# A change to a kernel

A Trainium2 kernel in raw Bass. Each change is traced through the code before it is run; then its result is given, and at the end why.

## The inputs

From the reference program:

~~~python
kernel_name = 'mk_vit_tower_cls_d1_tok_img256_r4_722f26'
~~~

The reference program's inputs, by name, type and shape:

~~~text
x: float32 [4, 64, 128, 64]
cls_tok: float32 [1, 1, 64]
L0_tok_W: float32 [64, 1152]
L0_attn_Wq: float32 [64, 64]
L0_attn_bq: float32 [64]
L0_attn_Wk: float32 [64, 64]
L0_attn_bk: float32 [64]
L0_attn_Wv: float32 [64, 64]
L0_attn_bv: float32 [64]
L0_attn_beta: float32 [2]
L0_ffn_Wg: float32 [64, 8]
L0_ffn_bg: float32 [8]
L0_ffn_W1: float32 [8, 64, 256]
L0_ffn_b1: float32 [8, 256]
L0_ffn_W2: float32 [8, 256, 64]
L0_ffn_b2: float32 [8, 64]
~~~

## The kernel

This version passes the check below. Parts that the changes do not touch are left out, as marked.

~~~python
from contextlib import ExitStack
import numpy as np
import concourse.bass as bass
from concourse import mybir
F32 = mybir.dt.float32
F16 = mybir.dt.float16
ALU = mybir.AluOpType
ACT = mybir.ActivationFunctionType
AX_X = mybir.AxisListType.X
B, C, T, V = 4, 64, 128, 64
PATCH, STRIDE = 16, 8
NP = T // STRIDE
NBLK = NP + 1
NF = 2 * (PATCH // 2 + 1)
D = 64
SEQ = V * NP
TILES = SEQ // 128
ALL = B * TILES + 1
CLS = B * SEQ
COLS = CLS + B
E, H = 8, 256
HT = E * H // 128
EPS = 1e-5
WSCALE = 64.0
# ... lines 25 to 31 left out
def build(nc, x, cls_tok, wf, wqk, wv, beta, wg, bg, w1, b1, w2, b2,
          dft, ident, qtab, ktab, negmask, before, sel, out):
    ctx = ExitStack()
    with ctx:
        def sb(name, shape, dt=F32):
            return ctx.enter_context(nc.sbuf_tensor(name, shape, dt))
        def sem(name):
            return ctx.enter_context(nc.semaphore(name))
# ... lines 40 to 43 left out
        AD, AE = ALL * D, ALL * E * E
        P32 = later(4 * SEQ, 2 * SEQ).rearrange("p (r n) -> p r n", r=2)
        Phi, Plo = (later(2 * SEQ * k, 2 * SEQ).bitcast(F16).rearrange("p (r n) -> p r n", r=4) for k in range(2))
        hid = later(0, 4 * SEQ).rearrange("p (r n) -> p r n", r=4)
        wspread = later(4 * SEQ, 2 * SEQ).rearrange("p (r n) -> p r n", r=2)
        own = 6 * SEQ
        normed2 = later(own, AD).rearrange("p (t d) -> p t d", d=D)
# ... lines 51 to 53 left out
        esum = later(own + 2 * AD + 2 * AE, SEQ)
        eterm = later(own + 2 * AD + 2 * AE + SEQ, SEQ)
        ident32 = sb("ident32", [128, 128])
        ident16 = sb("ident16", [128, 128], F16)
        wf_sb = sb("wf_sb", [OG * NF, OGROUPS, 128])
        dft_sb = sb("dft_sb", [OG * NF, OG * PATCH])
        G = sb("G", [128, 4, 2, 64])
# ... lines 61 to 66 stand in the diff
        squares = sb("squares", [128, TILES, D])
        normed = sb("normed", [128, TILES, 2, D])
        stats = sb("stats", [128, 5, TILES])
        half = sb("half", [128, TILES])
        xT = sb("xT", [D + 1, SEQ])
        QA = sb("QA", [128, COLS], F16)
# ... lines 73 to 78 stand in the diff
        Vh = sb("Vh", [128, B * TILES, D + 1], F16)
        Vl = sb("Vl", [128, B * TILES, D + 1], F16)
        Vc = sb("Vc", [1, D + 1])
        Pc = sb("Pc", [1, SEQ])
        Pz32 = sb("Pz32", [128, B * TILES])
        Pzh = sb("Pzh", [128, B * 33], F16)
        Pzl = sb("Pzl", [128, B * 33], F16)
        Pzc = sb("Pzc", [1, B])
        mpart = sb("mpart", [128, TILES, 3])
        mneg = sb("mneg", [128, TILES], F16)
# ... lines 89 to 95 stand in the diff
        w2_sb = sb("w2_sb", [128, HT, D])
        b1_sb = sb("b1_sb", [128, HT])
        wT = w1f[:, :].bitcast(F16)
        b2f = sb("b2f", [128, D])
        B2A = sb("B2A", [128, D], F16)
        B2B = sb("B2B", [128, D], F16)
        sel_sb = sb("sel_sb", [128, E // 2, 128], F16)
        wgf = sb("wgf", [128, E])
        GA = sb("GA", [128, E], F16)
        GB = sb("GB", [128, E], F16)
        bg_sb = sb("bg_sb", [128, E])
        before_sb = sb("before_sb", [128, E * E])
        logits = sb("logits", [128, ALL, E])
        rank = sb("rank", [128, ALL, E])
        top = sb("top", [128, ALL])
# ... lines 111 to 117 left out
        ps = ctx.enter_context(nc.psum_tensor("ps", [128, 8, 512], F32))
        def banks(first, count=1):
            return ps[:, first:first + count, :].rearrange("p b n -> p (b n)")
# ... lines 121 to 131 left out
        ones_set = sem("ones_set")
# ... lines 133 to 143 left out
        tok_done = sem("tok_done")
# ... lines 145 to 171 left out
        plo_done = sem("plo_done")
        hi_used = sem("hi_used")
# ... lines 174 to 180 stand in the diff
        cq_scored = sem("cq_scored")
        cq_exp = sem("cq_exp")
# ... lines 183 to 200 left out
        wT_hi = sem("wT_hi")
        wT_lo = sem("wT_lo")
# ... lines 203 to 208 stand in the diff
        term_ready = sem("term_ready")
        sum_ready = sem("sum_ready")
# ... lines 211 to 217 left out
        PART_RING, P_RING, SCORE_RING = 4, 2, 2
# ... lines 219 to 221 left out
        PAIRS = E // 2
# ... lines 223 to 233 left out
        N2 = B + 1
        LAST_SIDE = ("class scores", "T0", "T1", "T2", "G0", "class sums")
        FIRST_SIDE = ("W0", "T3", "W1", "G1", "hidden", "W2", "W3", "W4")
        EARLY = {2: "T4"}
        def tile_at(x):
            return 2 * (2 * (x // 4) + x % 2) + x % 4 // 2
# ... lines 240 to 245 left out
        def _(sp):
            for b in range(B):
# ... lines 248 to 253 left out
                if b >= 1:
                    sp.wait_ge(x_landed[b - 1], 64)
                    sp.sem_inc(x_ready, 1)
            sp.wait_ge(x_landed[B - 1], 64)
            sp.sem_inc(x_ready, 1)
            for b in range(B):
                sp.dma_start(KA[64:128, b * SEQ:(b + 1) * SEQ], ktab[:, 0:SEQ]).then_inc(ktab_landed, 16)
            sp.dma_start(KA[64:128, CLS:COLS], ktab[:, SEQ:SEQ + B]).then_inc(ktab_landed, 16)
# ... lines 262 to 264 left out
            sp.dma_start(w2_sb[:, :, :], w2.rearrange("e (j p) d -> p (e j) d", p=128)).then_inc(ffn_w_landed, 16)
# ... lines 266 to 274 left out
            with sp.Fori(0, B) as b:
                sp.wait_ge(tokens_done, b + 1)
                sp.dma_start(out[bass.ds(b, 1), 1:SEQ + 1, :].rearrange("a (i p) d -> p (a i) d", p=128),
                             h_tok[:, bass.ds(b * TILES, TILES), :]).then_inc(stored, 16)
            sp.wait_ge(stored, 16 * (B + 1))
        @block.scalar
        def _(act):
# ... lines 282 to 291 left out
            def square(k, rows, tiles):
                act.wait_ge(ln_centred, k + 1)
                nc.scalar.activation(squares[0:rows, 0:tiles, :], centred[0:rows, 0:tiles, :], ACT.Square).then_inc(ln_squared, 1)
            def copy_parts(b, first):
                act.wait_ge(emb_done, b + 1)
                if not first:
                    act.wait_ge(tok_done, b)
                for a in range(2):
                    rows = slice(64 * a, 64 * a + 64)
                    by_patch = banks(0, 3)[rows, V * a:V * (a + NP)].rearrange("p (n v) -> p v n", v=V)
                    nc.scalar.activation(parts[rows, :].rearrange("p (v n) -> p v n", n=NP), by_patch, ACT.Copy).then_inc(parts_copied, 1)
            def project_hi(k, cols, n):
                act.wait_ge(qk_done, k + 1)
                nc.scalar.activation(QB[0:64, cols], banks(6, 2)[0:64, 0:n], ACT.Copy, scale=QSCALE).then_inc(q_hi, 1)
                nc.scalar.activation(KB[64:128, cols], banks(6, 2)[64:128, 0:n], ACT.Copy).then_inc(k_hi, 1)
            square(0, B, 1)
            copy_parts(0, True)
            project_hi(0, slice(CLS, COLS), B)
# ... lines 310 to 320 stand in the diff
            nc.scalar.activation(B2A[:, :], b2f[:, :], ACT.Copy).then_inc(b2_hi, 1)
            def row_of_maxima(b):
                for k in range(2):
                    act.wait_ge(side_full[k], side(b, 10, k))
                    nc.scalar.activation(QA[64:65, bass.ds(b * SEQ + 512 * k, 512)], ps[64:65, 6 + k, :],
                                         ACT.Copy).then_inc(side_free[k], 1)
            def exponentials(b, last=False):
                for t in range(TILES):
                    act.wait_ge(score_done, b * TILES + t + 1)
                    act.wait_ge(hi_used, b * TILES + t + 1)
                    nc.scalar.activation(Phi[:, t % PART_RING, :], banks(2 * (t % 2), 2), ACT.Exp).then_inc(phi_done, 1)
# ... lines 332 to 338 stand in the diff
                    if t == 1 and not (isinstance(b, int) and b == 0):
                        square(N2 + b - 1, 128, TILES)
                    if last and 1 <= t <= len(LAST_SIDE):
                        beside(LAST_SIDE[t - 1])
            def beside(what):
                if what == "class scores":
                    act.wait_ge(consts_set, 3)
                    act.wait_ge(cq_scored, 1)
                    nc.scalar.activation(Pz32[:, :], ps[:, 6, 0:B * TILES], ACT.Exp).then_inc(cq_exp, 1)
                    nc.scalar.activation(diagonal(Pzh), ps[:, 6, 0:B * TILES].rearrange("p (b t) -> p b t", b=B), ACT.Exp).then_inc(cq_exp, 1)
                    nc.scalar.activation(Pzc[:, :], ps[0:1, 6, B * TILES:B * TILES + B], ACT.Exp).then_inc(cq_exp, 1)
                elif what[0] == "T":
                    c = int(what[1])
                    act.wait_ge(n2_T, c + 1)
                    nc.scalar.activation(FA[0:64, tokens_of(c)], banks(6, 2)[0:64, 0:128 * tile_count(c)], ACT.Copy).then_inc(f_hi, 1)
                elif what == "G1":
                    gate_exponentials(1)
                elif what[0] == "W":
                    c = int(what[1])
                    act.wait_ge(wT_cleared, 1)
                    act.wait_ge(wT_done, c + 1)
                    nc.scalar.activation(wT[0:64, wT_cols(c)], banks(6, 2)[0:64, 0:wT_count(c)], ACT.Copy).then_inc(wT_hi, 1)
                elif what == "hidden":
                    act.wait_ge(hcls_biased, 1)
                    nc.scalar.activation(hcls[:, :, :], hcls[:, :, :], ACT.Gelu).then_inc(hcls_gelu, 1)
# ... lines 364 to 367 left out
            act.sem_inc(exp_done, SCORE_RING)
# ... lines 369 to 371 left out
            with act.Fori(1, B - 1) as b:
                exponentials(b)
                row_of_maxima(b + 1)
# ... lines 375 to 393 stand in the diff
                    if u % 2 == 1:
                        p = u // 2
# ... lines 396 to 412 stand in the diff
        def _(dve):
            nc.vector.memset(h_tok[:, B * TILES, :], 0.0).then_inc(clstok_cleared, 1)
# ... lines 415 to 417 left out
            nc.vector.tensor_tensor(fold[:, :], ident32[:, 0:D], ident32[:, D:2 * D], ALU.add).then_inc(ident16_set, 1)
            nc.vector.memset(xT[D:D + 1, :], 1.0).then_inc(ones_set, 1)
            nc.vector.memset(QA[64:96, :], 0.0).then_inc(ones_set, 1)
            nc.vector.memset(Vh[:, :, D:D + 1], 1.0).then_inc(ones_set, 1)
            nc.vector.memset(Vl[:, :, D:D + 1], 0.0).then_inc(ones_set, 1)
            nc.vector.memset(Vc[:, D:D + 1], 1.0).then_inc(ones_set, 1)
            dve.wait_ge(emb_w_summed, 1)
            for k in range(-(-OGROUPS // OBANK)):
                o = OG * OBANK * k
                m = min(OG * OBANK, 64 - o)
                for h in range(2):
                    rows = slice(64 * h, 64 * h + 64)
# ... lines 430 to 432 left out
            nc.vector.tensor_scalar(qtab_sb[96:128, :], qtab_sb[96:128, :], qcol[96:128, 0:1], None, ALU.mult).then_inc(qaug_scaled, 1)
# ... lines 434 to 436 left out
            nc.vector.scalar_tensor_tensor(QA[96:128, 0:SEQ], qhi[96:128, 0:SEQ], qcol[96:128, 1:2],
                                           qtab_sb[96:128, 0:SEQ], ALU.mult, ALU.add).then_inc(qaug_ready, 1)
            nc.vector.scalar_tensor_tensor(QA[96:128, CLS:COLS], qhi[96:128, SEQ:SEQ + B], qcol[96:128, 1:2],
                                           qtab_sb[96:128, SEQ:SEQ + B], ALU.mult, ALU.add).then_inc(qaug_ready, 1)
            dve.wait_ge(qaug_ready, 1)
            for b in range(1, B):
                nc.vector.tensor_copy(QA[96:128, b * SEQ:(b + 1) * SEQ], QA[96:128, 0:SEQ]).then_inc(qaug_ready, 1)
            def spread(a, shape):
                return a.unsqueeze(2).broadcast_to(shape)
            def norm_centre(k, src, rows, tiles):
                r, s = slice(0, rows), slice(0, tiles)
                nc.vector.tensor_reduce(stats[r, 0, s], src, AX_X, ALU.add).then_inc(ln_sum, 1)
                dve.wait_ge(ln_sum, k + 1)
                nc.vector.tensor_scalar(stats[r, 1, s], stats[r, 0, s], 1.0 / D, None, ALU.mult).then_inc(ln_mean, 1)
                dve.wait_ge(ln_mean, k + 1)
                nc.vector.tensor_tensor(centred[r, s, :], src, spread(stats[r, 1, s], [rows, tiles, D]), ALU.subtract).then_inc(ln_centred, 1)
            def norm_variance(k, rows, tiles):
                r, s = slice(0, rows), slice(0, tiles)
                dve.wait_ge(ln_squared, k + 1)
                nc.vector.tensor_reduce(stats[r, 2, s], squares[r, s, :], AX_X, ALU.add).then_inc(ln_sumsq, 1)
                dve.wait_ge(ln_sumsq, k + 1)
                nc.vector.tensor_scalar(stats[r, 3, s], stats[r, 2, s], 1.0 / D, EPS, ALU.mult, ALU.add).then_inc(ln_var, 1)
            def norm_scale(k, rows, tiles, to=None):
                r, s = slice(0, rows), slice(0, tiles)
                dve.wait_ge(ln_rstd, k + 1)
                nc.vector.tensor_tensor(normed[r, s, 0, :] if to is None else to, centred[r, s, :], spread(stats[r, 4, s], [rows, tiles, D]), ALU.mult).then_inc(ln_done, 1)
            def take_transposed(k, n):
                dve.wait_ge(norm_T, k + 1)
                nc.vector.tensor_copy(xT[0:D, 0:n], banks(4, 2)[0:D, 0:n]).then_inc(xT_copied, 1)
            def project_lo(k, cols, n):
                dve.wait_ge(q_hi, k + 1)
                nc.vector.tensor_copy(QA[0:64, cols], QB[0:64, cols]).then_inc(hi_again, 1)
                nc.vector.scalar_tensor_tensor(QB[64:128, cols], banks(6, 2)[0:64, 0:n], QSCALE, QB[0:64, cols],
                                               ALU.mult, ALU.subtract).then_inc(q_lo, 1)
                dve.wait_ge(k_hi, k + 1)
                nc.vector.tensor_copy(KA[0:64, cols], KB[64:128, cols]).then_inc(hi_again, 1)
                nc.vector.tensor_tensor(KB[0:64, cols], banks(6, 2)[64:128, 0:n], KB[64:128, cols], ALU.subtract).then_inc(k_lo, 1)
            def take_values(k, tiles):
                dve.wait_ge(v_done, k + 1)
                values = ps[:, 4, :].rearrange("p (t d) -> p t d", d=D)
                nc.vector.tensor_copy(Vh[:, tiles, 0:D], values).then_inc(v_hi, 1)
                dve.wait_ge(v_hi, k + 1)
                nc.vector.tensor_tensor(Vl[:, tiles, 0:D], values, Vh[:, tiles, 0:D], ALU.subtract).then_inc(v_copied, 1)
            def take_tokens(b):
                dve.wait_ge(tok_done, b + 1)
# ... lines 482 to 486 left out
            for free in (v_copied, q_lo, k_lo):
                dve.sem_inc(free, 1)
            dve.wait_ge(cls_landed, 16)
            norm_centre(0, h_tok[0:B, B * TILES:ALL, :], B, 1)
            norm_variance(0, B, 1)
            norm_scale(0, B, 1)
            take_transposed(0, B)
            project_lo(0, slice(CLS, COLS), B)
            dve.wait_ge(v_done, 1)
            nc.vector.tensor_copy(Vc[:, 0:D], ps[0:1, 4, 0:D]).then_inc(v_copied, 1)
            dve.sem_inc(v_hi, 1)
            take_tokens(0)
            norm_variance(1, 128, TILES)
# ... lines 500 to 510 stand in the diff
            def class_maxima(b):
                if not (isinstance(b, int) and b == 0):
# ... lines 513 to 519 left out
            def tile_maxima(b, first, last):
                for i in range(first, last):
# ... lines 522 to 524 left out
            def all_maxima(b):
# ... lines 526 to 528 left out
                nc.vector.tensor_reduce(QA[64:65, bass.ds(CLS + b, 1)], mcls[:, 0:3], AX_X, ALU.max, negate=True).then_inc(mcls_ready, 1)
            def second_centre(c):
                apart(dve)
                dve.wait_ge(attn_added, c + 2)
                norm_centre(N2 + c, h_tok[:, bass.ds(c * TILES, TILES), :], 128, TILES)
            def second_scale(c):
# ... lines 535 to 541 stand in the diff
                r = rden[:, :].rearrange("p (a i) -> p a i", a=2).unsqueeze(3).broadcast_to([128, 2, 4, D])
                nc.vector.tensor_tensor(attn[:, :, :].rearrange("p (a i) d -> p a i d", a=2), sums[:, :, :, 0:D], r, ALU.mult).then_inc(acc_free, 1)
            def norm_low(c):
                dve.wait_ge(f_hi, c + 1)
                nc.vector.tensor_tensor(FA[64:128, tokens_of(c)], banks(6, 2)[0:64, 0:128 * tile_count(c)],
                                        FA[0:64, tokens_of(c)], ALU.subtract).then_inc(f_lo, 1)
# ... lines 548 to 565 left out
            def gate_weights(q):
# ... lines 567 to 571 left out
                step(q, 9, nc.vector.tensor_reduce(csum[:, 0, s], chosen[:, s, :], AX_X, ALU.add))
                step(q, 10, nc.vector.reciprocal(csum[:, 1, s], csum[:, 0, s]))
                for g in range(2):
                    nc.vector.tensor_tensor(wcur[:, s, g, 0:E], chosen[:, s, :], csum[:, 1, s].unsqueeze(2).broadcast_to([128, n, E]),
                                            ALU.mult).then_inc(w_ready, 1)
            def weights_low(c):
                dve.wait_ge(wT_hi, c + 1)
                nc.vector.tensor_tensor(wT[32:32 + E, wT_cols(c)], banks(6, 2)[32:32 + E, 0:wT_count(c)],
                                        wT[32:32 + E, wT_cols(c)], ALU.subtract).then_inc(wT_lo, 1)
            dve.sem_inc(acc_free, 1)
# ... lines 582 to 584 left out
            dve.wait_ge(w1_hi, 2)
            nc.vector.scalar_tensor_tensor(WB[:, :], w1f[:, 0:E * H], WSCALE, WA[:, :], ALU.mult, ALU.subtract).then_inc(w1_lo, 1)
# ... lines 587 to 592 stand in the diff
            nc.vector.memset(wT[64:128, :], 0.0).then_inc(wT_cleared, 1)
            class_maxima(1)
# ... lines 595 to 597 left out
            with dve.Fori(1, B - 1) as b:
# ... lines 599 to 601 left out
                norm_variance(N2 + b - 1, 128, TILES)
# ... lines 603 to 611 left out
            nc.vector.tensor_tensor(diagonal(Pzl), Pz32[:, :].rearrange("p (b t) -> p b t", b=B), diagonal(Pzh), ALU.subtract).then_inc(cq_split, 1)
# ... lines 613 to 622 left out
            nc.vector.scalar_tensor_tensor(mine, ps[0:B, 7, 0:D], rcls[:, :], mine, ALU.mult, ALU.add).then_inc(cq_added, 1)
            normalise(B - 1)
            second_centre(B - 1)
            gate_weights(0)
            norm_variance(N2 + B - 1, 128, TILES)
# ... lines 628 to 635 stand in the diff
                dve.wait_ge(fold_done, b + 1)
                nc.vector.tensor_tensor(tokens, ps[:, 6, :].rearrange("p (t d) -> p t d", d=D), tokens, ALU.add).then_inc(tokens_done, 1)
            def beside(what):
                if what[0] == "T":
                    norm_low(int(what[1]))
                elif what == "G1":
                    gate_ranks(1)
                    gate_weights(1)
                elif what[0] == "W":
                    weights_low(int(what[1]))
                elif what == "hidden":
# ... lines 647 to 672 stand in the diff
                                    wcur[0:B, B * TILES, 0, 0:E].unsqueeze(2).broadcast_to([B, E, D]), ALU.mult).then_inc(ocls_step, 1)
            nc.vector.tensor_tensor(mine, ps[0:B, 6, 0:D], mine, ALU.add).then_inc(ocls_step, 1)
            dve.wait_ge(ocls_step, 2)
# ... lines 676 to 683 stand in the diff
            nc.gpsimd.memset(half[:, :], -0.5).then_inc(consts_set, 1)
# ... lines 685 to 691 stand in the diff
                nc.gpsimd.tensor_tensor(stats[r, 4, s], stats[r, 3, s], half[r, s], ALU.pow).then_inc(ln_rstd, 1)
            pool.wait_ge(consts_set, 3)
            rstd(0, B, 1)
            with pool.Fori(1, B + 1) as k:
                rstd(k, 128, TILES)
            pool.sem_inc(attn_added, 1)
            def add_attention(b):
                apart(pool)
                pool.wait_ge(acc_free, b + 2)
                tokens = h_tok[:, bass.ds(b * TILES, TILES), :]
                nc.gpsimd.tensor_tensor(tokens, tokens, attn[:, :, :], ALU.add).then_inc(attn_added, 1)
            def low_parts(b, first, last):
                for t in range(first, last):
                    pool.wait_ge(exp_done, b * TILES + t + 1 + SCORE_RING)
                    pool.wait_ge(lo_used, b * TILES + t + 1)
                    nc.gpsimd.tensor_tensor(Plo[:, t % PART_RING, :], P32[:, t % P_RING, :], Phi[:, t % PART_RING, :],
                                            ALU.subtract).then_inc(plo_done, 1)
            pool.sem_inc(plo_done, P_RING)
            low_parts(0, 0, TILES)
            add_attention(0)
            with pool.Fori(1, B) as b:
                low_parts(b, 0, 3)
                rstd(N2 + b - 1, 128, TILES)
                low_parts(b, 3, TILES)
# ... lines 716 to 721 stand in the diff
            for r in range(OGROUPS):
                at = OG * PATCH * (r % OBANK)
                last = nc.tensor.matmul(ps[:, r // OBANK, at:at + OG * PATCH], wf_sb[:, r, :], dft_sb[:, :], start=True, stop=True)
            last.then_inc(emb_w_summed, 1)
            def embed(b, first):
                pe.wait_ge(x_ready, b + 1)
                if not first:
                    pe.wait_ge(parts_copied, 2 * b)
                blocks = xs[:, bass.ds(b * XB, XB)].rearrange("p (j q v) -> p j q v", q=4, v=V)
                for c, j0 in enumerate(range(0, NBLK, 8)):
# ... lines 732 to 736 left out
            def sum_halves(b, first):
                pe.wait_ge(parts_copied, 2 * (b + 1))
                if not first:
                    pe.wait_ge(tok_copied, b)
# ... lines 741 to 752 stand in the diff
                pe.wait_ge(k_lo, k + 1)
                for c in range(0, n, 512):
                    m = min(512, n - c)
                    last = nc.tensor.matmul(ps[:, 6 + c // 512, 0:m], wqk_sb[:, :], xT[:, c:c + m], start=True, stop=True)
                last.then_inc(qk_done, 1)
                for i in range(tiles):
                    last = nc.tensor.matmul(ps[0:rows, 4, D * i:D * i + D], xT[:, i * 128:i * 128 + rows], wv_sb[:, :], start=True, stop=True)
                last.then_inc(v_done, 1)
            pe.wait_ge(emb_w_ready, 6)
            embed(0, True)
# ... lines 763 to 775 stand in the diff
            def own(b, turn, bank):
                before_it = side(b, turn, bank) - 1
                if not (isinstance(before_it, int) and before_it == 0):
                    pe.wait_ge(side_free[bank], before_it)
            def turn(b, n):
                if n == 0:
                    own(b, n, 0)
                    for i in range(TILES):
                        nc.tensor.matmul(ps[:, 6, i:i + 1], QA[:, cols(b, 128 * i, 128)], KA[:, CLS:CLS + 1], start=True, stop=True)
                    nc.tensor.matmul(ps[0:1, 6, TILES:TILES + 1], QA[:, COLS - 1:COLS], KA[:, CLS:CLS + 1],
                                     start=True, stop=True).then_inc(side_full[0], 1)
                elif n == 1:
# ... lines 788 to 820 left out
            def sum_tile(i):
                return ps[:, 4 + i // 4, (D + 1) * (i % 4):(D + 1) * (i % 4 + 1)]
            def values_high(b, t):
# ... lines 824 to 826 left out
                for i in range(TILES):
                    for g, VX in enumerate((Vh, Vl)):
                        last = nc.tensor.matmul(sum_tile(i), Phi[:, t % PART_RING, 128 * i:128 * i + 128], VX[:, bass.ds(b * TILES + t, 1), :],
                                                start=(t == 0 and i % 4 == 0 and g == 0), stop=False, skip_group_check=True)
                last.then_inc(hi_used, 1)
            def values_low(b, t):
# ... lines 833 to 847 stand in the diff
                scores(b, 0)
                scores(b, 1)
            def attend(b, more):
                turn(b, 11)
                for t in range(TILES):
# ... lines 853 to 858 left out
                    if not more and t < len(LAST_SIDE):
                        beside(LAST_SIDE[t])
                    if t + 2 < TILES:
# ... lines 862 to 871 stand in the diff
                    last = nc.tensor.transpose(banks(6, 2)[0:D, 128 * i:128 * i + 128], normed2[:, c * TILES + i, :], ident32[:, :])
                last.then_inc(n2_T, 1)
            def gate(q):
                pe.wait_ge(w1_lo, 2)
                s = GATE_PARTS[q]
                for i in range(s.start, s.stop):
                    for g, W in enumerate((GA, GB)):
                        last = nc.tensor.matmul(ps[:, 6, E * i:E * i + E], FA[:, 128 * i:128 * i + 128], W[:, :], start=(g == 0), stop=(g == 1))
                last.then_inc(gate_done, 1)
            def transposed_weights(c):
                pe.wait_ge(w_ready, 2 if c < B - 1 else 4)
                for i in range(tile_count(c)):
                    last = nc.tensor.transpose(banks(6, 2)[0:64, 128 * i:128 * i + 128],
# ... lines 885 to 897 left out
            def class_sums():
# ... lines 899 to 904 left out
                nc.tensor.matmul(ps[0:B, 7, 0:D + 1], Pzc[:, :], Vc[:, :], start=False, stop=True).then_inc(cq_acc, 1)
            def class_hidden():
                for n in range(HT):
                    for g, W in enumerate((WA, WB)):
                        last = nc.tensor.matmul(ps[:, 6, B * n:B * n + B], W[:, 128 * n:128 * n + 128], FA[:, CLS:COLS], start=(g == 0), stop=(g == 1))
                last.then_inc(hcls_done, 1)
            def taken(what):
                n = int(what[1]) if what[1].isdigit() else 0
                pe.wait_ge(*{"class scores": (cq_exp, 3), "class sums": (cq_added, 1), "hidden": (hcls_biased, 1), "T": (f_lo, n + 1),
                             "G": (gate_step, GATE_STEPS * n + 1), "W": (wT_lo, n + 1), "S": (spread_copied, n + 1)}[what if len(what) > 2 else what[0]])
            held = [None]
            def beside(what):
                if held[0]:
                    taken(held[0])
                held[0] = what
                {"class scores": class_scores, "class sums": class_sums, "hidden": class_hidden,
                 "T": lambda: transposed_norm(int(what[1])), "G": lambda: gate(int(what[1])), "W": lambda: transposed_weights(int(what[1])),
                 "S": lambda: spread_weights(0, int(what[1]))}[what if len(what) > 2 else what[0]]()
# ... lines 923 to 929 stand in the diff
            pe.wait_ge(v_copied, B + 2)
            pe.wait_ge(qaug_ready, B + 1)
# ... lines 932 to 934 left out
            first_scores(0)
            with pe.Fori(0, B - 1) as b:
# ... lines 937 to 961 stand in the diff
                    pe.sem_inc(step_used, 1)
                else:
                    last.then_inc(step_used, 1)
            def spread_weights(b, p):
                for k in range(2):
                    last = nc.tensor.matmul(ps[:, 6 + k, :], sel_sb[:, p, :], wT[:, cols(b, 512 * k, 512)], start=True, stop=True)
                last.then_inc(spread_done, 1)
            def fold_sum(b):
                pe.wait_ge(sum_ready, (b + 1) * (PAIRS - 1))
                for i in range(TILES):
                    to = ps[:, 6, D * i:D * i + D]
                    nc.tensor.matmul(to, esum[:, 128 * i:128 * i + 128], fold[:, :], start=True, stop=False)
# ... lines 974 to 986 stand in the diff
                        p = u // 2
                        if first:
                            beside(f"S{p}")
                        else:
                            if p == 0:
                                pe.wait_ge(tokens_done, b)
                            else:
                                pe.wait_ge(spread_copied, b * PAIRS + p)
                            spread_weights(b, p)
                    outputs(b, u)
                    if first:
                        beside(FIRST_SIDE[u])
                    elif u == 0:
# ... lines 1000 to 1005 stand in the diff
            experts(0, first=True)
# ... lines 1007 to 1009 left out
            for g, W in enumerate((B2A, B2B)):
                nc.tensor.matmul(ps[0:B, 6, 0:D], wT[:, CLS:COLS], W[:, :], start=(g == 0), stop=(g == 1))
            for e in range(E):
                for j in range(2):
# ... lines 1014 to 1021 stand in the diff
    f, p = np.arange(PATCH // 2 + 1)[:, None], np.arange(PATCH)[None, :]
    angle = 2 * np.pi * f * p / PATCH
# ... lines 1024 to 1026 left out
    pos = np.concatenate([np.arange(1, SEQ + 1), np.zeros(B)])
# ... lines 1028 to 1030 left out
    qtab = np.zeros((32, SEQ + B), np.float32)
# ... lines 1032 to 1034 left out
    ktab = np.zeros((64, SEQ + B), np.float16)
    ktab[0] = 1
    ktab[32:44] = np.concatenate([hi, lo, hi])
    before = (np.arange(E)[None, :] < np.arange(E)[:, None]).astype(np.float32).reshape(1, E * E)
# ... lines 1039 to 1074 left out
~~~

## The check

Each version is built for the chip and then run in the instruction-level simulator with its race detector on. The run must end, and the outputs must be finite and agree with the reference within bounds. A version can fail by a data race, a semaphore race, a deadlock, NaN or inf, wrong values, a read of memory that it has not written, or a refusal by the build. The simulator fills memory that was never written with NaN and refuses most reads of bytes that still belong to an earlier tile.

## Change 1, to the kernel above

~~~diff
--- before.py
+++ after.py
@@ -61,6 +61,7 @@
         parts = sb("parts", [128, SEQ])
         fold = sb("fold", [128, D])
         wqk_sb = sb("wqk_sb", [D + 1, 128])
+        W2A, W2B = (parts[:, SEQ // 2 * k:SEQ // 2 * (k + 1)].bitcast(F16).rearrange("p (n d) -> p n d", d=D) for k in range(2))
         wv_sb = sb("wv_sb", [D + 1, D])
         h_tok = sb("h_tok", [128, B * TILES + 1, D])
         centred = sb("centred", [128, TILES, D])
@@ -73,6 +74,7 @@
         QB = sb("QB", [128, COLS], F16)
         KA = sb("KA", [128, COLS], F16)
         KB = sb("KB", [128, COLS], F16)
+        Hh, Hl = (t[:, 0:4 * SEQ].rearrange("p (r n) -> p r n", r=4) for t in (QA, QB))
         qtab_sb = sb("qtab_sb", [128, SEQ + B])
         qhi = sb("qhi", [128, SEQ + B], F16)
         qcol = sb("qcol", [128, 2])
@@ -89,7 +91,7 @@
         mcls = sb("mcls", [1, 4])
         rden = sb("rden", [128, TILES])
         attn = sb("attn", [128, TILES, D])
-        FA = sb("FA", [128, CLS + 512 * 2], F16)
+        FA = sb("FA", [128, CLS + 128], F16)
         w1f = sb("w1f", [128, COLS // 2])
         WA = sb("WA", [128, E * H], F16)
         WB = sb("WB", [128, E * H], F16)
@@ -174,7 +176,6 @@
         lo_used = sem("lo_used")
         v_hi = sem("v_hi")
         cq_split = sem("cq_split")
-        acc_done = sem("acc_done")
         acc_recip = sem("acc_recip")
         acc_free = sem("acc_free")
         attn_added = sem("attn_added")
@@ -203,6 +204,10 @@
         hid_done = sem("hid_done")
         gelu_done = sem("gelu_done")
         step_used = sem("step_used")
+        h_hi = sem("h_hi")
+        h_lo = [sem("h_lo_even"), sem("h_lo_odd")]
+        w2_hi = sem("w2_hi")
+        w2_lo = sem("w2_lo")
         pair_done = sem("pair_done")
         spread_done = sem("spread_done")
         spread_copied = sem("spread_copied")
@@ -310,11 +315,13 @@
             square(1, 128, TILES)
             with act.Fori(0, B - 1) as b:
                 copy_parts(b + 1, False)
+                square(b + 2, 128, TILES)
                 project_hi(b + 1, bass.ds(b * SEQ, SEQ), SEQ)
-                square(b + 2, 128, TILES)
             project_hi(B, slice((B - 1) * SEQ, B * SEQ), SEQ)
             act.wait_ge(ffn_w_landed, 80)
             nc.scalar.activation(WA[:, :], w1f[:, 0:E * H], ACT.Copy, scale=WSCALE).then_inc(w1_hi, 1)
+            act.wait_ge(tok_done, B)
+            nc.scalar.activation(W2A, w2_sb[:, :, :], ACT.Copy, scale=WSCALE).then_inc(w2_hi, 1)
             act.wait_ge(gate_w_landed, 64)
             nc.scalar.activation(GA[:, :], wgf[:, :], ACT.Copy, scale=WSCALE).then_inc(w1_hi, 1)
             act.wait_ge(b2_landed, 32)
@@ -332,7 +339,7 @@
                     act.wait_ge(plo_done, b * TILES + t + 1)
                     nc.scalar.activation(P32[:, t % P_RING, :], banks(2 * (t % 2), 2), ACT.Exp).then_inc(exp_done, 1)
                     if t == 0:
-                        act.wait_ge(acc_done, b + 1)
+                        act.wait_ge(lo_used, b * TILES + PART_RING)
                         for k in range(2):
                             act.wait_ge(side_full[k], side(b, 11, k))
                             nc.scalar.activation(Pc[:, 512 * k:512 * k + 512], ps[0:1, 6 + k, :], ACT.Exp).then_inc(side_free[k], 1)
@@ -375,19 +382,16 @@
             exponentials(B - 1, last=True)
             gate_exponentials(0)
             def gelu(b, x):
-                n = tile_at(x)
+                n = tile_at(x % HT)
                 act.wait_ge(hid_done, b * HT + x + 1)
-                if not (isinstance(b, int) and x < 4):
-                    act.wait_ge(step_used, b * (HT // 2) + x // 2 - 1)
+                if not (isinstance(b, int) and b == 0 and x < 4):
+                    act.wait_ge(h_lo[x % 2], b * (HT // 2) + x // 2 - 1)
                 nc.scalar.activation(hid[:, x % 4, :], banks(2 * (x % 2), 2), ACT.Gelu,
                                      bias=b1_sb[:, n:n + 1], scale=1.0 / WSCALE).then_inc(gelu_done, 1)
-            def experts(b, first=False):
-                if not first:
-                    gelu(b, 0)
-                    gelu(b, 1)
+            def experts(b, first=False, last=False):
                 for u in range(HT // 2):
                     for x in (2 * u + 2, 2 * u + 3):
-                        if x < HT:
+                        if x < HT or not last:
                             gelu(b, x)
                     if first and u in EARLY:
                         beside(EARLY[u])
@@ -396,17 +400,17 @@
                         act.wait_ge(spread_done, b * PAIRS + p + 1)
                         if not (first and p < 2):
                             act.wait_ge(term_ready, b * PAIRS + p - 1)
-                        nc.scalar.activation(wspread[:, p % 2, :], banks(6, 2), ACT.Copy).then_inc(spread_copied, 1)
+                        nc.scalar.activation(wspread[:, p % 2, :], banks(6, 2), ACT.Copy, scale=1.0 / WSCALE).then_inc(spread_copied, 1)
                     if first:
                         beside(FIRST_SIDE[u])
-                        if u == 0:
-                            square(N2 + B, 128, 1)
             gelu(0, 0)
             gelu(0, 1)
             square(N2 + B - 1, 128, TILES)
+            square(N2 + B, 128, 1)
             experts(0, first=True)
-            with act.Fori(1, B) as b:
+            with act.Fori(1, B - 1) as b:
                 experts(b)
+            experts(B - 1, last=True)
             act.wait_ge(ocls_step, 4)
             act.dma_start(out[:, 0, :], h_tok[0:B, B * TILES, :]).then_inc(stored, 16)
         @block.vector
@@ -500,11 +504,11 @@
             norm_scale(1, 128, TILES)
             with dve.Fori(0, B - 1) as b:
                 take_transposed(b + 1, SEQ)
-                project_lo(b + 1, bass.ds(b * SEQ, SEQ), SEQ)
-                take_values(b + 1, bass.ds(b * TILES, TILES))
                 take_tokens(b + 1)
                 norm_variance(b + 2, 128, TILES)
+                project_lo(b + 1, bass.ds(b * SEQ, SEQ), SEQ)
                 norm_scale(b + 2, 128, TILES)
+                take_values(b + 1, bass.ds(b * TILES, TILES))
             take_transposed(B, SEQ)
             project_lo(B, slice((B - 1) * SEQ, B * SEQ), SEQ)
             take_values(B, slice((B - 1) * TILES, B * TILES))
@@ -535,7 +539,7 @@
                 norm_scale(N2 + c, 128, TILES, normed2[:, bass.ds(c * TILES, TILES), :])
             def normalise(b):
                 sums = ps[:, 4:6, 0:4 * (D + 1)].rearrange("p a (i d) -> p a i d", d=D + 1)
-                dve.wait_ge(acc_done, b + 2)
+                dve.wait_ge(lo_used, (b + 1) * TILES + PART_RING)
                 nc.vector.reciprocal(rden[:, :].rearrange("p (a i) -> p a i", a=2), sums[:, :, :, D]).then_inc(acc_recip, 1)
                 dve.wait_ge(acc_recip, b + 1)
                 dve.wait_ge(attn_added, b + 1)
@@ -587,6 +591,8 @@
             nc.vector.scalar_tensor_tensor(GB[:, :], wgf[:, :], WSCALE, GA[:, :], ALU.mult, ALU.subtract).then_inc(w1_lo, 1)
             dve.wait_ge(b2_hi, 1)
             nc.vector.tensor_tensor(B2B[:, :], b2f[:, :], B2A[:, :], ALU.subtract).then_inc(b2_lo, 1)
+            dve.wait_ge(w2_hi, 1)
+            nc.vector.scalar_tensor_tensor(W2B, w2_sb[:, :, :], WSCALE, W2A, ALU.mult, ALU.subtract).then_inc(w2_lo, 1)
             dve.wait_ge(emb_done, B)
             nc.vector.memset(wcur, 0.0).then_inc(wcur_cleared, 1)
             dve.wait_ge(w1_lo, 1)
@@ -628,8 +634,6 @@
             second_scale(B - 1)
             dve.wait_ge(cq_added, 1)
             norm_centre(N2 + B, h_tok[:, B * TILES:ALL, :], 128, 1)
-            norm_variance(N2 + B, 128, 1)
-            norm_scale(N2 + B, 128, 1, normed2[:, B * TILES:ALL, :])
             def add_tokens(b):
                 tokens = h_tok[:, bass.ds(b * TILES, TILES), :]
                 apart(dve)
@@ -647,26 +651,42 @@
                     dve.wait_ge(hcls_done, 1)
                     nc.vector.scalar_tensor_tensor(hcls[:, :, :], ps[:, 6, 0:HT * B].rearrange("p (n c) -> p n c", c=B), 1.0 / WSCALE,
                                                    b1_sb[:, :].unsqueeze(2).broadcast_to([128, HT, B]), ALU.mult, ALU.add).then_inc(hcls_biased, 1)
-            def experts(b, first=False):
-                for p in range(PAIRS):
+            def split(b, x):
+                dve.wait_ge(gelu_done, b * HT + x + 1)
+                if not (isinstance(b, int) and b == 0 and x < 4):
+                    dve.wait_ge(step_used, b * (HT // 2) + x // 2 - 1)
+                nc.vector.tensor_copy(Hh[:, x % 4, :], hid[:, x % 4, :]).then_inc(h_hi, 1)
+                if x % 2 == 1:
+                    dve.wait_ge(h_hi, b * HT + x + 1)
+                    nc.vector.tensor_tensor(Hl[:, x % 4, :], hid[:, x % 4, :], Hh[:, x % 4, :], ALU.subtract).then_inc(h_lo[1], 1)
+            def term(b, p, first):
+                dve.wait_ge(spread_copied, b * PAIRS + p + 1)
+                dve.wait_ge(pair_done, b * PAIRS + p + 1)
+                if p == 0:
+                    nc.vector.tensor_tensor(esum, banks(4, 2), wspread[:, 0, :], ALU.mult).then_inc(term_ready, 1)
+                else:
+                    if not (first and p == 1):
+                        dve.wait_ge(sum_ready, b * (PAIRS - 1) + p - 1)
+                    nc.vector.tensor_tensor(eterm, banks(4, 2), wspread[:, p % 2, :], ALU.mult).then_inc(term_ready, 1)
+                    dve.wait_ge(term_ready, b * PAIRS + p + 1)
+                    nc.vector.tensor_tensor(esum, esum, eterm, ALU.add).then_inc(sum_ready, 1)
+            def experts(b, first=False, last=False):
+                for u in range(HT // 2):
+                    for x in (2 * u + 2, 2 * u + 3):
+                        if x < HT or not last:
+                            split(b, x)
+                    if first and u in EARLY:
+                        beside(EARLY[u])
+                    if u % 2 == 1:
+                        term(b, u // 2, first)
                     if first:
-                        if 2 * p in EARLY:
-                            beside(EARLY[2 * p])
-                        beside(FIRST_SIDE[2 * p])
-                    elif p == 0:
+                        beside(FIRST_SIDE[u])
+                    elif u == 0:
                         add_tokens(b - 1)
-                    dve.wait_ge(spread_copied, b * PAIRS + p + 1)
-                    dve.wait_ge(pair_done, b * PAIRS + p + 1)
-                    if p == 0:
-                        nc.vector.tensor_tensor(esum, banks(4, 2), wspread[:, 0, :], ALU.mult).then_inc(term_ready, 1)
-                    else:
-                        if not (isinstance(b, int) and p == 1):
-                            dve.wait_ge(sum_ready, b * (PAIRS - 1) + p - 1)
-                        nc.vector.tensor_tensor(eterm, banks(4, 2), wspread[:, p % 2, :], ALU.mult).then_inc(term_ready, 1)
-                        dve.wait_ge(term_ready, b * PAIRS + p + 1)
-                        nc.vector.tensor_tensor(esum, esum, eterm, ALU.add).then_inc(sum_ready, 1)
-                    if first:
-                        beside(FIRST_SIDE[2 * p + 1])
+            split(0, 0)
+            split(0, 1)
+            norm_variance(N2 + B, 128, 1)
+            norm_scale(N2 + B, 128, 1, normed2[:, B * TILES:ALL, :])
             experts(0, first=True)
             dve.wait_ge(ocls_done, 1)
             nc.vector.tensor_tensor(ocls[:, :, :], ps[0:B, 7, :].rearrange("p (e d) -> p e d", d=D),
@@ -676,8 +696,9 @@
             nc.vector.tensor_reduce(scls[:, :], ocls[:, :, :].rearrange("p e d -> p d e"), AX_X, ALU.add).then_inc(ocls_step, 1)
             dve.wait_ge(ocls_step, 3)
             nc.vector.tensor_tensor(mine, mine, scls[:, :], ALU.add).then_inc(ocls_step, 1)
-            with dve.Fori(1, B) as b:
+            with dve.Fori(1, B - 1) as b:
                 experts(b)
+            experts(B - 1, last=True)
             add_tokens(B - 1)
         @block.gpsimd
         def _(pool):
@@ -685,7 +706,6 @@
             nc.gpsimd.memset(Pzh[:, :], 0.0).then_inc(consts_set, 1)
             nc.gpsimd.memset(Pzl[:, :], 0.0).then_inc(consts_set, 1)
             nc.gpsimd.memset(normed[:, :, 1, :], 0.0).then_inc(ones_set, 1)
-            nc.gpsimd.memset(FA[:, CLS + 128:CLS + SEQ], 0.0).then_inc(ones_set, 1)
             def rstd(k, rows, tiles):
                 pool.wait_ge(ln_var, k + 1)
                 r, s = slice(0, rows), slice(0, tiles)
@@ -716,6 +736,12 @@
                 add_attention(b)
             rstd(N2 + B - 1, 128, TILES)
             rstd(N2 + B, 128, 1)
+            def split_low(b, x):
+                pool.wait_ge(h_hi, b * HT + x + 1)
+                nc.gpsimd.tensor_tensor(Hl[:, x % 4, :], hid[:, x % 4, :], Hh[:, x % 4, :], ALU.subtract).then_inc(h_lo[0], 1)
+            with pool.Fori(0, B) as b:
+                for x in range(0, HT, 2):
+                    split_low(b, x)
         @block.tensor
         def _(pe):
             pe.wait_ge(emb_w_landed, 32)
@@ -741,12 +767,13 @@
                 for i in range(TILES):
                     last = nc.tensor.matmul(ps[:, 3, D * i:D * i + D], parts[:, 128 * i:128 * i + 128], fold[:, :], start=True, stop=True)
                 last.then_inc(tok_done, 1)
-            def projections(k, tiles, rows):
+            def transposed(k, tiles, rows):
                 pe.wait_ge(ln_done, k + 1)
                 pe.wait_ge(v_copied, k + 1)
                 for i in range(tiles):
                     last = nc.tensor.transpose(banks(4, 2)[:, 128 * i:128 * i + rows], normed[0:rows, i, :, :].rearrange("p g d -> p (g d)"), ident32[0:rows, 0:rows])
                 last.then_inc(norm_T, 1)
+            def projections(k, tiles, rows):
                 n = rows * tiles
                 pe.wait_ge(xT_copied, k + 1)
                 pe.wait_ge(q_lo, k + 1)
@@ -763,13 +790,16 @@
             pe.wait_ge(ident_landed, 16)
             pe.wait_ge(ident16_set, 2)
             pe.wait_ge(proj_w_landed, 32)
-            pe.wait_ge(ones_set, 7)
+            pe.wait_ge(ones_set, 6)
+            transposed(0, 1, B)
             projections(0, 1, B)
             sum_halves(0, True)
             with pe.Fori(0, B - 1) as b:
                 embed(b + 1, False)
+                transposed(b + 1, TILES, 128)
+                sum_halves(b + 1, False)
                 projections(b + 1, TILES, 128)
-                sum_halves(b + 1, False)
+            transposed(B, TILES, 128)
             projections(B, TILES, 128)
             def cols(b, t, n):
                 return bass.ds(b * SEQ + t, n)
@@ -833,15 +863,14 @@
                 pe.wait_ge(plo_done, b * TILES + t + 1 + P_RING)
                 for i in range(TILES):
                     last = nc.tensor.matmul(sum_tile(i), Plo[:, t % PART_RING, 128 * i:128 * i + 128], Vh[:, bass.ds(b * TILES + t, 1), :],
-                                            start=False, stop=False, skip_group_check=True)
+                                            start=False, stop=(t == TILES - 1), skip_group_check=True)
                 last.then_inc(lo_used, 1)
             def class_values(b):
                 for k in range(2):
                     pe.wait_ge(side_free[k], side(b, 11, k))
                 for i in range(TILES):
-                    last = nc.tensor.matmul(sum_tile(i), Pc[:, 128 * i:128 * i + 128], Vc[:, :],
-                                            start=False, stop=True, skip_group_check=True)
-                last.then_inc(acc_done, 1)
+                    nc.tensor.matmul(sum_tile(i), Pc[:, 128 * i:128 * i + 128], Vc[:, :],
+                                     start=False, stop=False, skip_group_check=True)
             def first_scores(b):
                 for k in range(2):
                     pe.wait_ge(side_free[k], side(b, 10, k))
@@ -862,10 +891,10 @@
                         scores(b, t + 2)
                     if t > 0:
                         values_low(b, t - 1)
+                class_values(b)
                 if more:
                     first_scores(b + 1)
                 values_low(b, TILES - 1)
-                class_values(b)
             def transposed_norm(c):
                 pe.wait_ge(ln_done, N2 + c + 1)
                 for i in range(tile_count(c)):
@@ -923,7 +952,6 @@
             TURNS = [[0, 1], [2, 3], [4], [5, 6], [7], [8], [9], [10]]
             pe.sem_inc(hi_used, PART_RING)
             pe.sem_inc(lo_used, PART_RING)
-            pe.sem_inc(acc_done, 1)
             pe.wait_ge(q_lo, B + 2)
             pe.wait_ge(k_lo, B + 2)
             pe.wait_ge(hi_again, 2 * (B + 1))
@@ -937,25 +965,27 @@
                 attend(b, True)
             attend(B - 1, False)
             def hidden(b, x):
-                n = tile_at(x)
+                n = tile_at(x % HT)
                 if not (isinstance(b, int) and b == 0 and x < 2):
                     pe.wait_ge(gelu_done, b * HT + x - 1)
                 for g, W in enumerate((WA, WB)):
                     for k in range(2):
-                        last = nc.tensor.matmul(ps[:, 2 * (x % 2) + k, :], W[:, 128 * n:128 * n + 128], FA[:, cols(b, 512 * k, 512)],
+                        last = nc.tensor.matmul(ps[:, 2 * (x % 2) + k, :], W[:, 128 * n:128 * n + 128], FA[:, cols(b + x // HT, 512 * k, 512)],
                                                 start=(g == 0), stop=(g == 1))
                 last.then_inc(hid_done, 1)
             def outputs(b, u):
-                pe.wait_ge(gelu_done, b * HT + 2 * u + 2)
+                for o in range(2):
+                    pe.wait_ge(h_lo[o], b * (HT // 2) + u + 1)
                 if isinstance(b, int) and u == 0:
                     pe.wait_ge(acc_free, B + 1)
                 elif u % 2 == 0:
                     pe.wait_ge(term_ready, b * PAIRS + u // 2)
                 for k in range(2):
-                    for o in range(2):
-                        x = 2 * u + o
-                        last = nc.tensor.matmul(ps[64 * o:64 * o + 64, 4 + k, :], w2_sb[:, tile_at(x), :], hid[:, x % 4, 512 * k:512 * k + 512],
-                                                start=(u % 2 == 0), stop=(u % 2 == 1))
+                    for g, (W, HX) in enumerate(((W2A, Hh), (W2B, Hh), (W2A, Hl))):
+                        for o in range(2):
+                            x = 2 * u + o
+                            last = nc.tensor.matmul(ps[64 * o:64 * o + 64, 4 + k, :], W[:, tile_at(x), :], HX[:, x % 4, 512 * k:512 * k + 512],
+                                                    start=(u % 2 == 0 and g == 0), stop=(u % 2 == 1 and g == 2))
                 if u % 2 == 1:
                     last.then_inc(pair_done, 1)
                     pe.wait_ge(pair_done, b * PAIRS + u // 2 + 1)
@@ -974,13 +1004,11 @@
                     nc.tensor.matmul(to, wT[:, cols(b, 128 * i, 128)], B2A[:, :], start=False, stop=False)
                     last = nc.tensor.matmul(to, wT[:, cols(b, 128 * i, 128)], B2B[:, :], start=False, stop=True)
                 last.then_inc(fold_done, 1)
-            def experts(b, first=False):
+            def experts(b, first=False, last=False):
                 for u in range(HT // 2):
                     for x in (2 * u + 2, 2 * u + 3):
-                        if x < HT:
+                        if x < HT or not last:
                             hidden(b, x)
-                        else:
-                            hidden(b + 1, x - HT)
                     if first and u in EARLY:
                         beside(EARLY[u])
                     if u % 2 == 1:
@@ -1000,6 +1028,7 @@
                         pe.wait_ge(spread_copied, b * PAIRS)
                         fold_sum(b - 1)
             pe.wait_ge(ffn_w_landed, 80)
+            pe.wait_ge(w2_lo, 1)
             pe.wait_ge(exp_done, B * TILES + SCORE_RING)
             hidden(0, 0)
             hidden(0, 1)
@@ -1014,8 +1043,9 @@
                     last = nc.tensor.matmul(ps[0:B, 7, D * e:D * e + D], hcls[:, 2 * e + j, :], w2_sb[:, 2 * e + j, :], start=(j == 0), stop=(j == 1))
             last.then_inc(ocls_done, 1)
             pe.wait_ge(ocls_step, 2)
-            with pe.Fori(1, B) as b:
+            with pe.Fori(1, B - 1) as b:
                 experts(b)
+            experts(B - 1, last=True)
             pe.wait_ge(spread_copied, B * PAIRS)
             fold_sum(B - 1)
 def _tables():
~~~

### Trace

1. The hunks in order.
 - `W2A, W2B` are f16 views of `parts`. `Hh, Hl` are f16 views of `QA`, `QB`, columns 0 to 4*SEQ.
 - `FA` shrinks to CLS+128 columns. `acc_done` goes; `h_hi`, `h_lo[2]`, `w2_hi`, `w2_lo` come.
 - ACT: `square` moves before `project_hi`; `W2A` is written after `tok_done` B; the `Pc` write waits on `lo_used`; `gelu` waits on `h_lo`; `wspread` is scaled by 1/64; the loop becomes Fori(1, B-1) plus `experts(B - 1, last=True)`.
 - DVE: projection order, `normalise` wait, `W2B`, `split`, `term`, and the same loop split.
 - Pool: the FA memset goes, `split_low` comes.
 - PE: `transposed` is separated from `projections`, `ones_set` 7 becomes 6, `class_values` moves, `hidden` runs over the batch edge, `outputs` uses three f16 products, and the last batch is peeled.

2. Sizes: SEQ=1024, TILES=8, HT=16, PAIRS=4, CLS=4096. `parts` holds 1024 f32; each half is 512 f32 = 1024 f16 = 16*64, so W2A and W2B fit. Hh and Hl take 4096 of 4100 columns. FA needs CLS plus one 128-column class tile, which is its new size. Memory shrinks.

3. Does W2A overwrite `parts` while PE still reads it? The last reader is `sum_halves(B-1)`; `tok_done` counts B=4 and ACT has `act.wait_ge(tok_done, B)`. W2B follows `w2_hi`. PE has `pe.wait_ge(w2_lo, 1)` before use. Closed.

4. `ones_set`: DVE gives xT, QA, Vh, Vl, Vc = 5, Pool gives `normed` = 1, total 6. This matches the new wait.

5. Projection loop, trip b=0. PE: embed(1); transposed(1) needs `ln_done` 2 (norm_scale(1), before the loop) and `v_copied` 2 (preset plus class); sum_halves(1); projections(1). DVE: take_transposed(1), take_tokens(1), norm_variance(2), project_lo(1), norm_scale(2), take_values(1). ACT: copy_parts(1), square(2), project_hi(1). square(2) needs take_tokens(1), which needs sum_halves(1), which needs copy_parts(1): no cycle. Could norm_scale(2) overwrite `normed` under transposed(1)? DVE passed `norm_T` 2 earlier. xT is rewritten only after take_values waited on `v_done`. The last trip, b=2, has the same shape, then transposed(B), projections(B).

6. Attention. `lo_used` is preset to 4. The Pc write for b waits b*8+4, so all eight lows of b-1 are complete, and `class_values(b-1)` stands before the last of them on PE; the Trainium skill's TensorE page says matmuls complete in program order. `normalise(b)` waits (b+1)*8+4 = 12 for b=0, all eight lows. The final low carries stop. Closed.

7. Do Hh and Hl overwrite QA and QB too early? split(0,0) waits `gelu_done` 1, behind `hid_done` 1, behind PE's hidden(0,0), issued after all score matmuls. Closed.

8. Ring counts. gelu for x reuses hid slot x%4 and waits `h_lo[x % 2]` at b*8+x//2-1: for x=16, b=0 that is 7, and x=12 is the seventh even item. split waits `step_used` at the same number, the output step that read x-4. Pool's `split_low` waits `h_hi` b*16+x+1, which DVE raises only after its `step_used` wait, so Hl's slot is free too. `h_hi` totals 2+16+16+16+14=64, as Pool needs.

9. Start of the experts for deadlock. DVE: split(0,0), split(0,1), norm_variance(N2+B), norm_scale. ACT: gelu 0, gelu 1, two squares. Pool: rstd(N2+B), then split_low(0,0). PE's outputs(0,0) needs `h_lo` 1 and 1. gelu 0 and 1 have no h_lo wait, and split 1 makes its low part on DVE, so the chain runs. At u=1, split(0,4) waits `step_used` 1 from outputs(0,0), earlier on PE. No cycle.

10. Scaling: W2A+W2B is 64*w2, and wspread carries 1/64; wspread is read only in `term`. fold_sum uses wT and B2A, unscaled. The class path keeps `w2_sb`. Values agree.

11. The peeled batch. The rewritten conditions test `b == 0`, or use `first`. Does any condition still test only for an integer b? In `outputs`: `if isinstance(b, int) and u == 0: pe.wait_ge(acc_free, B + 1)` and otherwise `elif u % 2 == 0: pe.wait_ge(term_ready, b * PAIRS + u // 2)`. Before, b=3 came from `pe.Fori(1, B)`, so it was no int and waited for `term_ready` 12. Now `experts(B - 1, last=True)` passes int 3: at u=0 PE waits only for `acc_free` 5, met long before.

12. What that wait guarded: outputs(3,0) writes banks 4 and 5 with start=True. Their previous content is pair 3 of batch 2, read by DVE in term(2,3): `nc.vector.tensor_tensor(eterm, banks(4, 2), wspread[:, p % 2, :], ALU.mult).then_inc(term_ready, 1)`, the twelfth `term_ready`.

13. Does another wait cover it? PE's path to outputs(3,0): `pair_done` 12 is its own; hidden(3,2) and hidden(3,3) wait `gelu_done` 49 and 50, that is gelu(2,16) and gelu(2,17) on ACT, which wait on `h_lo` 23. The spread copy of (2,3) waits only for `term_ready` 10. The `h_lo` waits at 25 are met by Pool and by DVE's split(2,17), which DVE runs at u=7 immediately before `term(b, u // 2, first)`. fold_sum(2), with its `sum_ready` wait, comes after outputs(3,0) in the loop body. Nothing orders PE's write behind the DVE read.

14. Other peeled places: `hidden` tests b == 0, `term` tests `first`, and add_tokens and spread counts work with integer 3. Batches 1 and 2 still use a register b and keep the wait.

15. Weighing: the missing order in steps 11 to 13 lies on every run's path, at the edge from batch 2 to batch 3. The intervening hidden matmuls may delay the write in time, but they do not order it. The Trainium skill's PSUM page makes a TensorE write and a VectorE read of one bank and quadrant at the same time a collision, and its rule is to semaphore-guard PSUM by bank and quadrant. No earlier deadlock or value fault was found. The forecast is a data race on banks 4 and 5 in the last batch.

Verdict before the run: it fails with a data race (chance of passing: 5 in 100).

### Result

The version failed with a data race.

~~~text
PsumBankConflict: PSUM bank conflict (core 0): PE WRITE(ps) and the earlier DVE READ(ps) both use PSUM bank 4, partitions 0-31, and nothing orders them: the earlier instruction is DVE instruction #361 and engine PE is only synchronized with DVE instructions through #360.
Prior Instruction I-1469 : DVE TensorTensor wait:S[sum_ready]>=R[DVE_tmp_1466] out=[dt.float32@xs_set+15616:[[17408, 128], [1, 1024]]] in=[dt.float32@ps_set+2048:[[4096, 128], [1, 1024]], dt.float32@xs_set+5120:[[17408, 128], [1, 1024]]] op=AluOpType.mult  update:S[term_ready]++1
Current Instruction I-3879 :  PE Matmult wait:S[acc_free]>=5 out=[dt.float32@ps_set+2048:[[4096, 64], [1, 512]]] in=[dt.float16@QA_set:[[4100, 128], [1, 512]], dt.float16@parts_set:[[2048, 128], [1, 64]]] start_tensor_calc=True stop_tensor_calc=False tile_size=(128, 64) tile_position=(0, 0) 
~~~

## Trying a fix

Steps 11 to 13 found this fault: PE's matmul with `acc_free` >= 5 writes bank 4 unordered after DVE #361, the odd-slot `eterm` read ending batch 2. A repair must restrict the `acc_free` branch to batch 0, so that batch 3 reaches the printed `term_ready` 12 wait.

~~~diff
--- before.py
+++ after.py
@@ -977,5 +977,5 @@
                 for o in range(2):
                     pe.wait_ge(h_lo[o], b * (HT // 2) + u + 1)
-                if isinstance(b, int) and u == 0:
+                if isinstance(b, int) and b == 0 and u == 0:
                     pe.wait_ge(acc_free, B + 1)
                 elif u % 2 == 0:
~~~

With b=3 and u=0 the `elif` waits for `term_ready` 12, the increment on the last read of banks 4 and 5 in batch 2. That read needs `pair_done` 12 and `spread_copied` 12, both supplied before outputs(3,0), so no cycle appears. Batch 0 keeps `acc_free` 5, and the looped batches are unchanged. The other printed integer tests already name batch 0. The remaining risk is a later fault in the peeled batch or numerical bounds that the race stopped from showing. Chance of passing: 90 in 100.

The patched version passed the check.

The run confirms that batch 3, sent to the `term_ready` wait, clears the race and ends with values in bounds; the patched version was not run on a chip. The patch cures the fault and gives up no part of the change or needed overlap. "A repair must restrict" is too strong: a separate `term_ready` wait for the peeled batch would also order the write. "Both supplied before outputs(3,0)" holds for `pair_done` only: ACT supplies `spread_copied` 12, and nothing ahead of the `term_ready` wait in outputs(3,0) itself orders that before its matmuls. It does not depend on that output, so there is still no cycle. "The other printed integer tests already name batch 0" is not exact either: the one in `own` tests whether the count `before_it` is 0.

## Why change 1 failed

The rule is that a test by type stands for the first batch only while every later batch is a register. It comes from `with pe.Fori(1, B) as b:`, which sent batch 3 to the `elif` and so protected banks 4 and 5.

The fault is real on a chip: the Trainium skill's PSUM page says that a TensorE write meeting a VectorE read raises an error, and that the read mostly gets wrong data; without overlap, unread sums could be overwritten.

The trace in hindsight. The forecast before the first run was right, and by the right cause. Steps 11 to 13 decided it, and they hold: the type test, the lost wait, and the search for another covering wait.

Step 8's total of 64 is right, but "as Pool needs" is not exact: Pool's highest wait on `h_hi` is 63, and the wait for 64 is DVE's, in `split`.

The pass of the patched version settles the doubts of steps 3 to 10 for the checker: `parts` reuse, the QA and QB overlay, the rings and the 1/64 scale.

To carry over. When a loop's last trip is peeled into a call with a Python integer, check each `isinstance(b, int)` test that stood for the first trip, and count which wait the peeled trip now takes.
